# A change to a kernel

A Trainium2 kernel in raw Bass. Each change is traced through the code before it is run; then its result is given, and at the end why.

## The inputs

From the reference program:

~~~python
kernel_name = 'mk_adj_resnorm_d2_adj_r2_c3e8ef'
_drawn_inputs = setup_inputs
def setup_inputs(seed: int=0):
    np.random.seed(seed)
    _w = jnp.asarray
    def _rec_inputs():
        import jax
        import jax.numpy as jnp
        _gk = jax.random.key(seed)
        x = -0.000929 + 1 * jax.random.normal(jax.random.fold_in(_gk, 1), (8192, 128), jnp.float32)
        _a = jax.random.bernoulli(jax.random.fold_in(_gk, 2), 0.000244141, (8192, 8192))
        _a = jnp.logical_or(_a, jnp.swapaxes(_a, -1, -2))
        _a = jnp.logical_or(_a, jnp.eye(8192, dtype=bool))
        _af = _a.astype(jnp.float32)
        _af = _af * jax.random.uniform(jax.random.fold_in(_gk, 3), (8192, 8192), jnp.float32, 0.05, 1)
        adj = _af
        return (x, adj)
    x, adj = _rec_inputs()
    def _L0_gnn_setup():
        import jax, jax.numpy as jnp
        import numpy as np
        OVERFLOW_MARGIN = 1e-08
        N, D, OUT = (4096, 128, 128)
        key = jax.random.key(seed)
        k1, k2, k3 = jax.random.split(key, 3)
        values = jax.random.normal(k1, (N, D), dtype=jnp.float32)
        adjacency = jax.random.uniform(k2, (N, N), dtype=jnp.float32)
        W = jax.random.normal(k3, (D, OUT), dtype=jnp.float32) * 0.05
        b = jnp.zeros((OUT,), dtype=jnp.float32)
        return {'values': values, 'adjacency': adjacency, 'W': W, 'b': b}
    _L0_gnn_all = _L0_gnn_setup()
    _L0_gnn_in = {k: v for k, v in _L0_gnn_all.items() if k in ('W', 'b')}
    del _L0_gnn_all
    def _L1_gnn_setup():
        import jax, jax.numpy as jnp
        import numpy as np
        N = 8192
        C = 128
        F = 128
        key = jax.random.key(seed)
        k1, k2, k3, k4 = jax.random.split(key, 4)
        X = jax.random.normal(k1, (N, C), dtype=jnp.float32)
        adj = jax.random.uniform(k2, (N, N), dtype=jnp.float32)
        W = jax.random.normal(k3, (C, F), dtype=jnp.float32) * 0.05
        b = jax.random.normal(k4, (F,), dtype=jnp.float32) * 0.05
        return {'X': X, 'adj': adj, 'W': W, 'b': b}
    _L1_gnn_all = _L1_gnn_setup()
    _L1_gnn_in = {k: v for k, v in _L1_gnn_all.items() if k in ('W', 'b')}
    del _L1_gnn_all
    return {'x': x, 'adj': adj, 'L0_gnn_W': _L0_gnn_in['W'], 'L0_gnn_b': _L0_gnn_in['b'], 'L1_gnn_W': _L1_gnn_in['W'], 'L1_gnn_b': _L1_gnn_in['b']}
def setup_inputs(seed=0):
    import zlib
    import numpy as np
    out = dict(_drawn_inputs(seed))
    spreads = {'L0_gnn_b': (0.0, 0.1)}
    factors = {}
    for name, (base, spread) in spreads.items():
        noise = np.random.default_rng([zlib.crc32(name.encode()), seed]).standard_normal(out[name].shape)
        drawn = base * np.exp(spread * noise) if base else spread * noise
        out[name] = jnp.asarray(drawn.astype(out[name].dtype))
    for name, factor in factors.items():
        out[name] = (out[name] * factor).astype(out[name].dtype)
    return out
~~~

## The kernel

This version passes the check below. Parts that the changes do not touch are left out, as marked.

~~~python
from contextlib import ExitStack
import concourse.bass as bass
from concourse import mybir
P = 128
N = 8192
T = 512
Q = T // P
NB = N // T
TILE = Q * T
HALF = TILE // 2
HQ = Q // 2
NEAR = [3] * NB
FAR_PARTS = 4
OWN_SLOTS = 3
LENT1_SLOTS = 16
LENT3_SLOTS = 6
RING = 4
MORE = 2
AHEAD = {1: 0, 2: 0, 3: 1}
BANKS = 6
SCALE_LAG = 1
SPLIT_LAG = 2
TURN_EVERY, TURN1_LAG, FEATURES1_LAG = 2, 3, 1
ROWS3 = [r for k in range(NB // 2) for r in (NB - 1 - k, k)]
ALU = mybir.AluOpType
ACT = mybir.ActivationFunctionType
AX = mybir.AxisListType
F32 = mybir.dt.float32
F32R = mybir.dt.float32r
def held(j):
    return min(j, NEAR[j])
def early(i, j):
    return i + held(j) >= j
def far_width(i):
    return T * len([j for j in range(i, NB) if not early(i, j)])
def far_pieces(i, t):
    width, out = far_width(i), []
    for q in range(Q):
        first, last = max(q * width, t * TILE), min((q + 1) * width, (t + 1) * TILE)
        if first < last:
            out.append((q, t - q * width // TILE, first - t * TILE, last - t * TILE))
    return out
def row_order(i):
    left = [(1, i, j) for j in range(i)]
    wait = [(1, i, j) for j in range(i, NB) if early(i, j)]
    far = [(0, i, t) for t in range(far_width(i) // T)]
    spread = sorted([((k + 0.5) / len(left), e) for k, e in enumerate(left)] +
                    [((k + 0.5) / len(far), e) for k, e in enumerate(far)])
    return [e for _, e in spread] + wait
def up(i):
    return NB - 1 - i
class Plan:
    def __init__(self):
        self.loads = [e for i in range(NB) for e in row_order(i)]
        self.loads += [(2, i, j) for i in reversed(range(NB - 1)) for j in reversed(range(i + 1, NB))]
        self.loads += [(3, i, j) for i in ROWS3 for j in reversed(range(i + 1))]
        number = {key: n for n, key in enumerate(self.loads)}
        self.takes, self.pe_before = [], {}
        needs, order = [], []
        def take(sweep, i, j, layers, scaled=False):
            n = number[(sweep, i, j)]
            late = NB * (j + 1) + SCALE_LAG
            needs.append(max(n, min(late, NB * NB - 1) if scaled else 0, needs[-1] if needs else 0))
            order.append(max(n, late if scaled else 0, order[-1] if order else 0))
            self.takes.append((n, i, j, layers))
        def scaled_takes(i):
            for k in range(held(i) + 1):
                take(1, i - k, i, (0,), scaled=True)
        for i in range(NB):
            done = i == 0
            for j in range(i):
                if not done and (number[(1, i, j)] > i * NB + SCALE_LAG or j == i - 1):
                    scaled_takes(i - 1)
                    done = True
                take(1, i, j, (0,))
            self.pe_before.setdefault(len(self.takes), []).extend([("features0", i), ("degree", i)])
        scaled_takes(NB - 1)
        for sweep, i, j in self.loads[NB * NB:]:
            take(sweep, i, j, (0, 1) if sweep == 2 and not early(i, j) else (1,))
        self.end = len(self.takes)
        self.needs = needs
        self.group = []
        first, self.last = {}, {}
        for u, (n, i, j, layers) in enumerate(self.takes):
            of = {}
            for layer in layers:
                kind = ("early0" if early(i, j) else "late0") if layer == 0 else ("right1" if j > i else "left1")
                g = of[layer] = (kind, i)
                first.setdefault(g, u)
                self.last[g] = u
            self.group.append(of)
        self.first = first
        feature_needed = {}
        for u, (_, i, j, layers) in enumerate(self.takes):
            if 1 in layers:
                feature_needed.setdefault(j, u)
        self.late_rows = [i for i in reversed(range(NB)) if ("late0", i) in first]
        self.turn0, self.turn1, self.features1 = {}, {}, {}
        before = -TURN_EVERY
        for i in reversed(range(NB)):
            end = self.last[("late0", i) if i in self.late_rows else ("early0", i)]
            need = feature_needed[i]
            before = self.turn0[i] = min(max(end + 2, before + TURN_EVERY), need)
            self.turn1[i] = min(before + TURN1_LAG, need)
            self.features1[i] = min(self.turn1[i] + FEATURES1_LAG, need)
        self.empty = {g: u + 1 for g, u in self.last.items()}
        for i in range(NB):
            if i not in self.late_rows:
                self.empty[("early0", i)] = max(self.turn0[i] - 1, self.last[("early0", i)] + 1)
        self.turn_out = {}
        for m, i in enumerate(ROWS3):
            g = ("left1", i)
            if m >= 2:
                self.empty[g] = max(self.empty[g], self.turn_out[ROWS3[m - 2]])
            self.turn_out[i] = self.empty[g] + 1
            if m >= 1:
                self.turn_out[i] = max(self.turn_out[i], self.turn_out[ROWS3[m - 1]] + 2)
        for table, kind in ((self.turn0, "turn0"), (self.turn1, "turn1"), (self.features1, "features1")):
            for i in reversed(range(NB)):
                self.pe_before.setdefault(min(table[i], self.end), []).append((kind, i))
        for i in ROWS3:
            self.pe_before.setdefault(min(self.turn_out[i], self.end), []).append(("turn_out", i))
        self.bank, self.bank_turn = {}, {}
        ends, used = [-1] * BANKS, [0] * BANKS
# ... lines 125 to 130 left out
        lo_order = []
        for u, (n, i, j, layers) in enumerate(self.takes):
            key = (order[u] + SPLIT_LAG, 0.3)
            lo_order.append(max(key, lo_order[-1] if lo_order else key))
        self.take_of = {n: u for u, (n, _, _, _) in enumerate(self.takes)}
        last_late0 = max(self.last[g] for g in self.last if g[0] == "late0")
        self.lent_again = last_late0
        self.natives = len([u for u in self.takes if self.loads[u[0]][0] == 1])
        holds = [None] * (OWN_SLOTS + LENT1_SLOTS + LENT3_SLOTS)
        self.slot, self.held_before = [], []
        for n, (sweep, i, j) in enumerate(self.loads):
# ... lines 142 to 146 left out
            def free_at(s):
                m = holds[s]
                if m is None:
                    return -1 if s < OWN_SLOTS + LENT1_SLOTS else needs[last_late0]
                if m not in self.take_of:
                    return m
                return needs[self.take_of[m]]
# ... lines 154 to 158 left out
        self.buffer, self.half_before, where = [], [], {}
        for u, (n, _, _, _) in enumerate(self.takes):
            sweep = self.loads[n][0]
            ring = [(0, b) for b in range(RING)] + ([(sweep, b) for b in range(MORE)] if sweep == 3 else [])
            for half in range(2):
                if u < self.natives:
                    self.buffer.append(None)
                    self.half_before.append(None)
                    continue
                first_use = 2 * self.natives - 1, 2 * last_late0 + 1
                b = min(ring, key=lambda b: where.get(b, first_use[b[0] == 3]))
                self.buffer.append(b)
                self.half_before.append(where.get(b, first_use[b[0] == 3]))
                where[b] = 2 * u + half
        self.landings, seen = [], [0] * len(holds)
        self.summed, self.far_summed, total, far_total = [], [], 0, 0
        for n, (sweep, i, j) in enumerate(self.loads):
# ... lines 176 to 182 left out
        def ahead(k, sub):
            return k + AHEAD[self.loads[self.takes[k][0]][0]] if sub and k < self.end else k
        def hi_key(k, sub):
            k = ahead(k, sub)
            return (order[k], 0.25, k, sub) if k < self.end else (inf, 0, k, sub)
        def lo_key(k, sub):
            k = ahead(k, sub)
            return (*lo_order[k], k, sub) if k < self.end else (inf, 0, k, sub)
        act, dve, pool = [], [], []
        for u in range(self.natives, self.end):
            act.append((hi_key(u, 0), "high", u))
            dve.append((lo_key(u, 0), "low", u))
        for n in range(NB * NB):
            if self.loads[n][0] == 1:
                dve.append(((n, 0, 0, 0), "sum", n))
            else:
                act.append(((n, 0, 0, 0), "far", n))
        self.splits = [j for j in reversed(range(NB)) if any(not early(i, j) for i in range(j))]
        for j in self.splits:
            at = number[(2, max(i for i in range(j) if not early(i, j)), NB - 1)] - 2
            act.append(((at, 0.2, 0, 0), "split_high", j))
            dve.append(((at + SPLIT_LAG, 0.31, 0, 0), "split_low", j))
        for i in range(NB):
            row = NB * (i + 1)
            dve.append(((row - 1, 0.4, 0, 0), "fold", i))
            dve.append(((row, 0.1, 0, 0), "take_degree", i))
            act.append(((row, 0.15, 0, 0), "root", i))
            dve.append(((row + SCALE_LAG, 0.2, 0, 0), "make_scale", i))
            dve.append(((row + SCALE_LAG, 0.21, 0, 0), "features0", i))
        for g in self.last:
            k = self.empty[g]
            (act if g[0] in ("early0", "right1") else dve).append(
                ((hi_key if g[0] in ("early0", "right1") else lo_key)(k, 1), "empty_" + g[0], g[1]))
            if g[0] == "right1" or (g[0] == "early0" and g[1] in self.late_rows):
                pool.append(((k, 2, 0), "store_" + g[0], g[1]))
        for i in reversed(range(NB)):
            k0, k1, k2 = self.turn0[i], self.turn1[i], self.features1[i]
            split = min(k0 + 1, k1)
            dve.append((lo_key(k0, 3), "add_x", i))
            act.append((hi_key(split, 4), "root_x1", i))
            dve.append((lo_key(split, 5), "make_x1", i))
            act.append((hi_key(k1, 6), "x1_columns", i))
            act.append((hi_key(k2, 7), "features1_high", i))
            dve.append((lo_key(k2, 8), "features1_low", i))
            pool.append(((split, 5, 0), "store_x1", i))
            free = self.turn0[i + 2] if i + 2 < NB else self.first[("early0", NB - 1)]
            if i + 2 >= NB:
                free = self.last[("early0", NB - 1)] - 1
            pool.append(((max(k0 - 5, free), 9, up(i)), "load_x", i))
        for m, i in enumerate(ROWS3):
            k = self.turn_out[i]
            dve.append((lo_key(k, 3), "add_x1", i))
            act.append((hi_key(k + 1, 4), "root_out", i))
            dve.append((lo_key(k + 1, 5), "make_out", i))
            pool.append(((k + 1, 5, 0), "store_out", i))
            free = self.turn_out[ROWS3[m - 2]] if m >= 2 else self.features1[0]
            pool.append(((max(self.empty[("left1", i)] - 6, free), 9, m), "load_x1", i))
        self.act = [e[1:] for e in sorted(act)]
        self.dve = [e[1:] for e in sorted(dve)]
        self.pool = [e[1:] for e in sorted(pool)]
    def nth(self, engine, kinds):
        return {(kind, i): m for m, (kind, i) in enumerate(e for e in engine if e[0] in kinds)}
def gnn_kernel(
    nc: bass.Bass,
    x_rows: bass.AP,
# ... lines 248 to 257 left out
):
    plan = Plan()
    loads, takes, end = plan.loads, plan.takes, plan.end
    SLOTS = OWN_SLOTS + LENT1_SLOTS + LENT3_SLOTS
    with ExitStack() as ctx:
        def sem(name):
            return ctx.enter_context(nc.semaphore(name))
        top = [-(-nc.sbuf_base // 64) * 64]
        def at(offset, name, shape, dtype=F32):
            return nc.alloc_sbuf_tensor_at(name, shape, dtype, offset=offset)
        def take_bytes(nbytes):
            offset = top[0]
            top[0] += -(-nbytes // 64) * 64
            return offset
        def put(name, shape, dtype=F32):
            nbytes = 4
            for d in shape[1:]:
                nbytes *= d
            return at(take_bytes(nbytes), name, shape, dtype)
# ... lines 277 to 283 left out
        low_ring = {0: at(ring_at + RING * HALF * 4, "low0", [P, RING, HALF], F32R)}
        own = put("own", [P, OWN_SLOTS, TILE])
        lent1 = at(feat0_at + feats, "lent1", [P, LENT1_SLOTS, TILE])
        lent3 = at(feat0_at, "lent3", [P, LENT3_SLOTS, TILE])
# ... lines 288 to 303 left out
        x1_t = at(scratch + 24 * T, "x1_t", [P, T])
        y_t = at(scratch + 24 * T, "y_t", [P, 2, T])
        w_sb = put("w_sb", [P, P])
        b_sb = put("b_sb", [P, P])
        ident = put("ident", [P, P])
        ident_r = put("ident_r", [P, P], F32R)
        ones = put("ones", [P, 1])
        scale = put("scale", [P, NB, 2, Q])
        far_parts = put("far_parts", [P, NB, Q, FAR_PARTS])
        far = put("far", [P, Q])
        deg = put("deg", [P, 2, Q])
        root = put("root", [P, 2, Q])
        inv = put("inv", [P, 2, Q])
        margin = put("margin", [P, 2, Q])
        stats = put("stats", [P, Q, 6])
        moments = put("moments", [P, Q, 2])
        var = put("var", [P, Q])
        sdev = put("sdev", [P, Q])
        rstd = put("rstd", [P, Q])
        def raw(n):
            s = plan.slot[n]
            if s < OWN_SLOTS:
                return own[:, s, :]
            s -= OWN_SLOTS
            return lent1[:, s, :] if s < LENT1_SLOTS else lent3[:, s - LENT1_SLOTS, :]
        def high(m):
            ring, b = plan.buffer[m]
            return high_ring[ring][:, b, :]
        def low(m):
            ring, b = plan.buffer[m]
            return low_ring[ring][:, b, :]
        acc = [ctx.enter_context(nc.psum_tensor(f"acc{b}", [P, T], F32)) for b in range(BANKS)]
        turned = ctx.enter_context(nc.psum_tensor("turned", [P, T], F32))
        mixed = ctx.enter_context(nc.psum_tensor("mixed", [P, T], F32))
# ... lines 338 to 357 left out
        degree_done = sem("degree_done")
        deg_ready = sem("deg_ready")
        root_ready = sem("root_ready")
        scale_ready = sem("scale_ready")
        feat0_ready = sem("feat0_ready")
        split_ready = sem("split_ready")
        staged = sem("staged")
        sums_stored = [sem(f"sums_stored{r}") for r in range(2)]
        sums0_ready = sem("sums0_ready")
        turn0_done = sem("turn0_done")
        h_ready = sem("h_ready")
        var_ready = sem("var_ready")
        sdev_ready = sem("sdev_ready")
        x1_ready = sem("x1_ready")
        turn1_done = sem("turn1_done")
        x1_t_ready = sem("x1_t_ready")
        mixed1_done = sem("mixed1_done")
        feat1_high_ready = sem("feat1_high_ready")
        feat1_ready = sem("feat1_ready")
        x1_stored = sem("x1_stored")
        y_t_ready = sem("y_t_ready")
        turn_out_done = sem("turn_out_done")
        z_ready = sem("z_ready")
        out_ready = sem("out_ready")
        out_stored = [sem(f"out_stored{r}") for r in range(2)]
        dve_step = sem("dve_step")
        norm = plan.nth(plan.dve, ("make_x1", "make_out"))
        stage_at = plan.nth([e for e in plan.act if e[0] == "empty_right1" or
                             (e[0] == "empty_early0" and e[1] in plan.late_rows)],
                            ("empty_early0", "empty_right1"))
        third = {i: m for m, i in enumerate(ROWS3)}
        def ring_of_x(i):
            r = up(i) % 2
            loaded = sum(16 * (2 if k in plan.late_rows else 1) for k in range(i, NB) if up(k) % 2 == r)
            return r, loaded
        def ring_of_x1(i):
            r = third[i] % 2
            before = ring_of_x(0 if up(0) % 2 == r else 1)[1]
            loaded = sum(16 * (2 if k != NB - 1 else 1) for k in ROWS3[:third[i] + 1] if third[k] % 2 == r)
            return r, before + loaded
        block = ctx.enter_context(nc.Block())
        @block.sync
        def _(sp):
            sp.dma_start(w_sb[:, :], w0).then_inc(const_landed, 16)
            sp.dma_start(b_sb[:, :], b0.partition_broadcast(P)).then_inc(const_landed, 16)
            for n, (sweep, i, j) in enumerate(loads):
# ... lines 404 to 407 left out
                m = plan.held_before[n]
                if m is not None:
                    if loads[m][0] == 0:
                        sp.wait_ge(far_summed, plan.far_summed[m])
# ... lines 412 to 416 left out
                elif plan.slot[n] >= OWN_SLOTS + LENT1_SLOTS:
                    sp.wait_ge(halves_used, 2 * plan.lent_again + 2)
                source = adj_far[plan.far_summed[n] - 1] if sweep == 0 else adj_tiles[i, j]
                sp.dma_start(raw(n), source).then_inc(tile_landed[plan.slot[n]], 16)
        @block.gpsimd
        def _(pool):
            nc.gpsimd.memset(ident[:, :], 0.0).then_inc(zeroed, 1)
            pool.wait_ge(zeroed, 1)
            nc.gpsimd.affine_select(out=ident[:, :], in_=ident[:, :], compare_op=ALU.not_equal, fill=1.0,
                                    base=0, pattern=[[-1, P]], channel_multiplier=1).then_inc(ident_ready, 1)
            pool.wait_ge(ident_ready, 1)
            nc.gpsimd.tensor_copy(ident_r[:, :], ident[:, :]).then_inc(ident_ready, 1)
            def stored(layer, i):
                m = stage_at[("empty_right1" if layer else "empty_early0", i)]
                pool.wait_ge(sums_stored[m % 2], 16 * (m // 2 + 1))
            for kind, i in plan.pool:
                if kind in ("store_early0", "store_right1"):
                    m = stage_at[(kind.replace("store", "empty"), i)]
                    pool.wait_ge(staged, m + 1)
                    pool.dma_start(sums_rows[int(kind == "store_right1"), i], stage[:, m % 2, :])\
                        .then_inc(sums_stored[m % 2], 16)
                elif kind == "load_x":
                    r, _ = ring_of_x(i)
                    if i >= NB - 2:
                        pool.wait_ge(scale_ready, NB)
                        if i == NB - 1:
                            pool.dma_start(w_sb[:, :], w1).then_inc(const1_landed, 16)
                            pool.dma_start(b_sb[:, :], b1.partition_broadcast(P)).then_inc(const1_landed, 16)
                    else:
                        pool.wait_ge(h_ready, up(i) - 1)
                    pool.dma_start(x_in[:, r], x_rows[i]).then_inc(x_landed[r], 16)
                    if i in plan.late_rows:
                        stored(0, i)
                        pool.wait_ge(turn0_done, up(i) - 1)
# ... lines 451 to 475 left out
        def _(pe):
            for u in range(end + 1):
                for kind, i in plan.pe_before.get(u, []):
                    if kind == "features0":
                        if i == 0:
# ... lines 481 to 496 left out
                    elif kind == "turn0":
                        if i == NB - 1:
                            pe.wait_ge(ident_ready, 2)
                            pe.wait_ge(deg_ready, NB)
                        else:
                            pe.wait_ge(h_ready, up(i))
# ... lines 503 to 547 left out
                if u < plan.natives:
# ... lines 549 to 551 left out
                    for q in range(Q):
                        mm = nc.tensor.matmul(bank, feat0[:, j * Q + q, :], raw(n)[:, q * T:(q + 1) * T],
                                              start=(u == plan.first[g] and q == 0),
                                              stop=(u == plan.last[g] and q == Q - 1))
                        if q % HQ == HQ - 1:
                            mm.then_inc(halves_used, 1)
                    continue
                for half in range(2):
                    a_high, a_low = high(2 * u + half), low(2 * u + half)
                    pe.wait_ge(low_ready, 2 * (u - plan.natives) + half + 1)
                    if half == 1 and u == plan.last.get(("left1", i)):
                        bank = acc[plan.bank[("left1", i)]]
                        for q in range(Q):
# ... lines 565 to 568 left out
                    for layer in layers:
                        g = plan.group[u][layer]
                        for c in range(HQ):
                            q = half * HQ + c
                            chunk = slice(c * T, (c + 1) * T)
                            f_high, f_low = (f[layer][:, j * Q + q, :] for f in (feat_high, feat_low))
# ... lines 575 to 577 left out
                            mm = nc.tensor.matmul(bank, f_low, a_high[:, chunk], start=False,
                                                  stop=(u == plan.last[g] and q == Q - 1))
                    mm.then_inc(halves_used, 1)
        @block.scalar
        def _(act):
            for kind, i in plan.act:
                if kind == "high":
                    n = takes[i][0]
                    act.wait_ge(tile_landed[plan.slot[n]], 16 * plan.landings[n])
                    if i == plan.natives:
                        act.wait_ge(tile_summed, plan.summed[-1])
                        act.wait_ge(far_summed, plan.far_summed[-1])
                    for half in range(2):
                        m = 2 * i + half
                        act.wait_ge(halves_used, plan.half_before[m] + 1)
                        nc.scalar.copy(high(m), raw(n)[:, half * HALF:(half + 1) * HALF])\
                            .then_inc(high_ready, 1)
                elif kind == "far":
# ... lines 596 to 598 left out
                    _, r, t = loads[i]
                    for q, k, first, past in far_pieces(r, t):
                        piece = raw(i)[:, first:past]
                        ins = nc.scalar.activation(piece, piece, ACT.Copy, accum_out=far_parts[:, r, q, k:k + 1])
                    ins.then_inc(far_summed, 1)
                elif kind == "split_high":
                    if i == plan.splits[0]:
                        act.wait_ge(halves_used, 2 * plan.natives)
                        act.wait_ge(tile_summed, plan.summed[-1])
                        act.wait_ge(far_summed, plan.far_summed[-1])
                    nc.scalar.copy(feat_high[0][:, i * Q:(i + 1) * Q, :], feat0[:, i * Q:(i + 1) * Q, :])\
                        .then_inc(split_high_ready, 1)
                elif kind == "root":
                    act.wait_ge(deg_ready, i + 1)
                    nc.scalar.activation(root[:, :, :], deg[:, :, :], ACT.Sqrt).then_inc(root_ready, 1)
                elif kind in ("empty_early0", "empty_right1"):
                    g = (kind[6:], i)
                    b = plan.bank[g]
                    act.wait_ge(halves_used, 2 * plan.last[g] + 2)
                    if (kind, i) in stage_at:
                        m = stage_at[(kind, i)]
                        if m >= 2:
                            act.wait_ge(sums_stored[m % 2], 16 * (m // 2))
                        nc.scalar.copy(stage[:, m % 2, :], acc[b][:, :]).then_inc(bank_emptied[b], 1)
                        act.wait_ge(bank_emptied[b], plan.bank_turn[g] + 1)
                        act.sem_inc(staged, 1)
                    else:
                        if i >= NB - 2:
                            act.wait_ge(scale_ready, NB)
                        else:
                            act.wait_ge(turn0_done, up(i) - 1)
                        nc.scalar.copy(sums_in[:, up(i) % 2, :], acc[b][:, :]).then_inc(bank_emptied[b], 1)
                        act.wait_ge(bank_emptied[b], plan.bank_turn[g] + 1)
                        act.sem_inc(sums0_ready, 1)
                elif kind in ("root_x1", "root_out"):
                    act.wait_ge(var_ready, norm[(kind.replace("root", "make"), i)] + 1)
                    nc.scalar.activation(sdev[:, :], var[:, :], ACT.Sqrt).then_inc(sdev_ready, 1)
                elif kind == "x1_columns":
                    act.wait_ge(turn1_done, up(i) + 1)
                    nc.scalar.copy(x1_t[:, :], mixed[:, :]).then_inc(x1_t_ready, 1)
                elif kind == "features1_high":
                    act.wait_ge(mixed1_done, up(i) + 1)
                    for q in range(Q):
                        ins = nc.scalar.activation(feat_high[1][:, i * Q + q, :], mixed_q[:, q, :], ACT.Copy,
                                                   scale=scale[:, i, 1, q:q + 1])
                    ins.then_inc(feat1_high_ready, 1)
        @block.vector
        def _(dve):
            taken = [0]
            def then(ins):
                taken[0] += 1
                ins.then_inc(dve_step, 1)
                dve.wait_ge(dve_step, taken[0])
            nc.vector.memset(margin[:, 1, :], 0.0)
            nc.vector.memset(margin[:, 0, :], 1e-8)
            nc.vector.memset(far_parts[:, :, :, :], 0.0)
            nc.vector.memset(ones[:, :], 1.0).then_inc(consts_ready, 1)
            dve.wait_ge(consts_ready, 1)
            def heron(dst, square, guess):
                then(nc.vector.tensor_scalar(guess, guess, 1e-30, None, ALU.max))
                then(nc.vector.reciprocal(dst, guess))
                then(nc.vector.tensor_tensor(dst, dst, square, ALU.mult))
                then(nc.vector.tensor_tensor(dst, dst, guess, ALU.add))
            def moments_of_h():
                for q in range(Q):
                    ins = nc.vector.bn_stats(stats[:, q, :], h[:, q, :])
                then(ins)
                for q in range(Q):
                    ins = nc.vector.bn_aggr(moments[:, q, :], stats[:, q, :])
                then(ins)
                nc.vector.tensor_scalar(var[:, :], moments[:, :, 1], 1e-5, None, ALU.add).then_inc(var_ready, 1)
            def normalise(m, dst, done):
                dve.wait_ge(sdev_ready, m + 1)
                heron(rstd[:, :], var[:, :], sdev[:, :])
                then(nc.vector.tensor_scalar(rstd[:, :], rstd[:, :], 0.5, None, ALU.mult))
                then(nc.vector.reciprocal(rstd[:, :], rstd[:, :]))
                for q in range(Q):
                    ins = nc.vector.tensor_scalar(dst[:, q, :], h[:, q, :], moments[:, q, 0:1], rstd[:, q:q + 1],
                                                  ALU.subtract, ALU.mult)
                ins.then_inc(done, 1)
            in_row = 0
            for kind, i in plan.dve:
                if kind == "low":
                    n = takes[i][0]
                    for half in range(2):
                        m = 2 * i + half
                        dve.wait_ge(high_ready, m - 2 * plan.natives + 1)
                        nc.vector.tensor_tensor(low(m), raw(n)[:, half * HALF:(half + 1) * HALF],
                                                high(m).bitcast(F32), ALU.subtract).then_inc(low_ready, 1)
                elif kind == "sum":
# ... lines 689 to 693 left out
                    else:
                        dve.wait_ge(tile_summed, plan.summed[i] - 1)
                        ins = nc.vector.tensor_tensor(run[:, :], run[:, :], raw(i), ALU.add)
                    ins.then_inc(tile_summed, 1)
                    in_row += 1
                elif kind == "fold":
                    in_row = 0
                    dve.wait_ge(tile_summed, plan.summed[NB * (i + 1) - 1])
                    then(nc.vector.tensor_tensor(run[:, :HALF], run[:, :HALF], run[:, HALF:], ALU.add))
                    if i > 0:
                        dve.wait_ge(degree_done, i)
                    nc.vector.tensor_tensor(rowsum[:, :], run[:, :T], run[:, T:HALF], ALU.add).then_inc(row_folded, 1)
                elif kind == "take_degree":
                    dve.wait_ge(degree_done, i + 1)
                    if i > 0:
                        dve.wait_ge(root_ready, i)
                        dve.wait_ge(scale_ready, i)
                    dve.wait_ge(far_summed, plan.far_summed[NB * (i + 1) - 1])
                    then(nc.vector.tensor_reduce(far[:, :], far_parts[:, i, :, :], AX.X, ALU.add))
                    nc.vector.tensor_tensor(deg[:, 0, :], turned[:, 0:Q], far[:, :], ALU.add)
                    nc.vector.scalar_tensor_tensor(out=deg[:, 1, :], in0=turned[:, 0:Q], scalar=1.0, in1=far[:, :],
                                                   op0=ALU.add, op1=ALU.add).then_inc(deg_ready, 1)
                elif kind == "make_scale":
                    dve.wait_ge(mixed0_done, i + 1)
                    if i > 0:
                        dve.wait_ge(feat0_ready, i)
                    for q in range(Q):
                        ins = nc.vector.tensor_tensor(biased[:, q, :], mixed_q[:, q, :], b_sb[:, :], ALU.add)
                    ins.then_inc(mixed0_used, 1)
                    dve.wait_ge(root_ready, i + 1)
                    heron(inv[:, :, :], deg[:, :, :], root[:, :, :])
                    then(nc.vector.scalar_tensor_tensor(out=inv[:, :, :], in0=inv[:, :, :], scalar=0.5,
                                                        in1=margin[:, :, :], op0=ALU.mult, op1=ALU.add))
                    nc.vector.reciprocal(scale[:, i, :, :], inv[:, :, :]).then_inc(scale_ready, 1)
                elif kind == "features0":
                    dve.wait_ge(scale_ready, i + 1)
                    for q in range(Q):
                        ins = nc.vector.tensor_scalar(feat0[:, i * Q + q, :], biased[:, q, :],
                                                      scale[:, i, 0, q:q + 1], None, ALU.mult)
                    ins.then_inc(feat0_ready, 1)
                elif kind == "split_low":
                    k = plan.splits.index(i)
                    dve.wait_ge(split_high_ready, k + 1)
                    rows = slice(i * Q, (i + 1) * Q)
                    nc.vector.tensor_tensor(feat_low[0][:, rows, :], feat0[:, rows, :],
                                            feat_high[0][:, rows, :].bitcast(F32), ALU.subtract).then_inc(split_ready, 1)
                elif kind == "empty_late0":
                    g = ("late0", i)
                    b, (r, loaded) = plan.bank[g], ring_of_x(i)
                    dve.wait_ge(halves_used, 2 * plan.last[g] + 2)
                    dve.wait_ge(x_landed[r], loaded)
                    nc.vector.tensor_tensor(sums_in[:, r, :], sums_in[:, r, :], acc[b][:, :], ALU.add)\
                        .then_inc(bank_emptied[b], 1)
                    dve.wait_ge(bank_emptied[b], plan.bank_turn[g] + 1)
                    dve.sem_inc(sums0_ready, 1)
                elif kind == "add_x":
# ... lines 750 to 754 left out
                    for q in range(Q):
                        ins = nc.vector.scalar_tensor_tensor(
                            out=h[:, q, :], in0=turned_q[:, q, :], scalar=scale[:, i, 0, q:q + 1],
                            in1=x_in[:, r, q, :], op0=ALU.mult, op1=ALU.add)
                    ins.then_inc(h_ready, 1)
                    dve.wait_ge(h_ready, up(i) + 1)
                    moments_of_h()
                elif kind == "make_x1":
                    if i < NB - 1:
                        dve.wait_ge(turn1_done, up(i))
                        dve.wait_ge(x1_stored, 16 * up(i))
                    normalise(norm[(kind, i)], x1, x1_ready)
                elif kind == "features1_low":
                    dve.wait_ge(feat1_high_ready, up(i) + 1)
                    for q in range(Q):
                        ins = nc.vector.scalar_tensor_tensor(
                            out=feat_low[1][:, i * Q + q, :], in0=mixed_q[:, q, :], scalar=scale[:, i, 1, q:q + 1],
                            in1=feat_high[1][:, i * Q + q, :].bitcast(F32), op0=ALU.mult, op1=ALU.subtract)
                    ins.then_inc(feat1_ready, 1)
                elif kind == "empty_left1":
                    g = ("left1", i)
                    b, m, (r, loaded) = plan.bank[g], third[i], ring_of_x1(i)
                    dve.wait_ge(halves_used, 2 * plan.last[g] + 2)
                    if m >= 2:
                        dve.wait_ge(turn_out_done, m - 1)
                    if i == NB - 1:
                        ins = nc.vector.tensor_copy(y_t[:, r, :], acc[b][:, :])
                    else:
                        dve.wait_ge(x_landed[r], loaded)
                        ins = nc.vector.tensor_tensor(y_t[:, r, :], acc[b][:, :], sums_in[:, r, :], ALU.add)
                    ins.then_inc(bank_emptied[b], 1)
                    dve.wait_ge(bank_emptied[b], plan.bank_turn[g] + 1)
                    dve.sem_inc(y_t_ready, 1)
                elif kind == "add_x1":
# ... lines 789 to 802 left out
                    nc.vector.scalar_tensor_tensor(out=h[:, :, :], in0=z[:, :, :], scalar=0.0,
                                                   in1=x_in[:, r], op0=ALU.max, op1=ALU.add).then_inc(z_ready, 1)
                    dve.wait_ge(z_ready, 2 * m + 2)
                    moments_of_h()
                elif kind == "make_out":
# ... lines 808 to 810 left out
                    else:
                        for r in range(2):
                            dve.wait_ge(sums_stored[r], 16 * len([k for k in stage_at.values() if k % 2 == r]))
                    normalise(norm[(kind, i)], o[:, m % 2], out_ready)
def kernel(x, adj, L0_gnn_W, L0_gnn_b, L1_gnn_W, L1_gnn_b):
# ... lines 816 to 832 left out
    args = [nc.dram_tensor(name, a.shape, F32, kind="ExternalInput").ap() for name, a in arrays.items()]
    args.append(nc.dram_tensor("out_rows", (NB, P, Q, P), F32, kind="ExternalOutput").ap())
    args.append(nc.dram_tensor("x1_rows", (NB, P, Q, P), F32, kind="Internal").ap())
    args.append(nc.dram_tensor("sums_rows", (2, NB, P, T), F32, kind="Internal").ap())
# ... lines 837 to 841 left out
~~~

## The check

Each version is built for the chip and then run in the instruction-level simulator with its race detector on. The run must end, and the outputs must be finite and agree with the reference within bounds. A version can fail by a data race, a semaphore race, a deadlock, NaN or inf, wrong values, a read of memory that it has not written, or a refusal by the build. The simulator fills memory that was never written with NaN and refuses most reads of bytes that still belong to an earlier tile.

## Change 1, to the kernel above

~~~diff
--- before.py
+++ after.py
@@ -55,7 +55,7 @@
         self.loads += [(2, i, j) for i in reversed(range(NB - 1)) for j in reversed(range(i + 1, NB))]
         self.loads += [(3, i, j) for i in ROWS3 for j in reversed(range(i + 1))]
         number = {key: n for n, key in enumerate(self.loads)}
-        self.takes, self.pe_before = [], {}
+        self.takes, self.pe_before, self.degree_at = [], {}, []
         needs, order = [], []
         def take(sweep, i, j, layers, scaled=False):
             n = number[(sweep, i, j)]
@@ -74,6 +74,7 @@
                     done = True
                 take(1, i, j, (0,))
             self.pe_before.setdefault(len(self.takes), []).extend([("features0", i), ("degree", i)])
+            self.degree_at.append(len(self.takes))
         scaled_takes(NB - 1)
         for sweep, i, j in self.loads[NB * NB:]:
             take(sweep, i, j, (0, 1) if sweep == 2 and not early(i, j) else (1,))
@@ -206,7 +207,7 @@
             row = NB * (i + 1)
             dve.append(((row - 1, 0.4, 0, 0), "fold", i))
             dve.append(((row, 0.1, 0, 0), "take_degree", i))
-            act.append(((row, 0.15, 0, 0), "root", i))
+            pool.append(((self.degree_at[i], 0, 0), "root", i))
             dve.append(((row + SCALE_LAG, 0.2, 0, 0), "make_scale", i))
             dve.append(((row + SCALE_LAG, 0.21, 0, 0), "features0", i))
         for g in self.last:
@@ -219,7 +220,7 @@
             k0, k1, k2 = self.turn0[i], self.turn1[i], self.features1[i]
             split = min(k0 + 1, k1)
             dve.append((lo_key(k0, 3), "add_x", i))
-            act.append((hi_key(split, 4), "root_x1", i))
+            pool.append(((split, 4, 0), "rstd_x1", i))
             dve.append((lo_key(split, 5), "make_x1", i))
             act.append((hi_key(k1, 6), "x1_columns", i))
             act.append((hi_key(k2, 7), "features1_high", i))
@@ -227,12 +228,12 @@
             pool.append(((split, 5, 0), "store_x1", i))
             free = self.turn0[i + 2] if i + 2 < NB else self.first[("early0", NB - 1)]
             if i + 2 >= NB:
-                free = self.last[("early0", NB - 1)] - 1
+                free = max(self.last[("early0", NB - 1)] - 1, self.degree_at[NB - 1])
             pool.append(((max(k0 - 5, free), 9, up(i)), "load_x", i))
         for m, i in enumerate(ROWS3):
             k = self.turn_out[i]
             dve.append((lo_key(k, 3), "add_x1", i))
-            act.append((hi_key(k + 1, 4), "root_out", i))
+            pool.append(((k + 1, 4, 0), "rstd_out", i))
             dve.append((lo_key(k + 1, 5), "make_out", i))
             pool.append(((k + 1, 5, 0), "store_out", i))
             free = self.turn_out[ROWS3[m - 2]] if m >= 2 else self.features1[0]
@@ -313,12 +314,13 @@
         far = put("far", [P, Q])
         deg = put("deg", [P, 2, Q])
         root = put("root", [P, 2, Q])
+        half = put("half", [P, 2, Q])
+        minus_half = put("minus_half", [P, Q])
         inv = put("inv", [P, 2, Q])
         margin = put("margin", [P, 2, Q])
         stats = put("stats", [P, Q, 6])
         moments = put("moments", [P, Q, 2])
         var = put("var", [P, Q])
-        sdev = put("sdev", [P, Q])
         rstd = put("rstd", [P, Q])
         def raw(n):
             s = plan.slot[n]
@@ -367,7 +369,8 @@
         turn0_done = sem("turn0_done")
         h_ready = sem("h_ready")
         var_ready = sem("var_ready")
-        sdev_ready = sem("sdev_ready")
+        rstd_ready = sem("rstd_ready")
+        powers_ready = sem("powers_ready")
         x1_ready = sem("x1_ready")
         turn1_done = sem("turn1_done")
         x1_t_ready = sem("x1_t_ready")
@@ -426,6 +429,9 @@
                                     base=0, pattern=[[-1, P]], channel_multiplier=1).then_inc(ident_ready, 1)
             pool.wait_ge(ident_ready, 1)
             nc.gpsimd.tensor_copy(ident_r[:, :], ident[:, :]).then_inc(ident_ready, 1)
+            nc.gpsimd.memset(half[:, :, :], 0.5).then_inc(powers_ready, 1)
+            nc.gpsimd.memset(minus_half[:, :], -0.5).then_inc(powers_ready, 1)
+            pool.wait_ge(powers_ready, 2)
             def stored(layer, i):
                 m = stage_at[("empty_right1" if layer else "empty_early0", i)]
                 pool.wait_ge(sums_stored[m % 2], 16 * (m // 2 + 1))
@@ -435,6 +441,12 @@
                     pool.wait_ge(staged, m + 1)
                     pool.dma_start(sums_rows[int(kind == "store_right1"), i], stage[:, m % 2, :])\
                         .then_inc(sums_stored[m % 2], 16)
+                elif kind == "root":
+                    pool.wait_ge(deg_ready, i + 1)
+                    nc.gpsimd.tensor_tensor(root[:, :, :], deg[:, :, :], half[:, :, :], ALU.pow).then_inc(root_ready, 1)
+                elif kind in ("rstd_x1", "rstd_out"):
+                    pool.wait_ge(var_ready, norm[(kind.replace("rstd", "make"), i)] + 1)
+                    nc.gpsimd.tensor_tensor(rstd[:, :], var[:, :], minus_half[:, :], ALU.pow).then_inc(rstd_ready, 1)
                 elif kind == "load_x":
                     r, _ = ring_of_x(i)
                     if i >= NB - 2:
@@ -608,9 +620,6 @@
                         act.wait_ge(far_summed, plan.far_summed[-1])
                     nc.scalar.copy(feat_high[0][:, i * Q:(i + 1) * Q, :], feat0[:, i * Q:(i + 1) * Q, :])\
                         .then_inc(split_high_ready, 1)
-                elif kind == "root":
-                    act.wait_ge(deg_ready, i + 1)
-                    nc.scalar.activation(root[:, :, :], deg[:, :, :], ACT.Sqrt).then_inc(root_ready, 1)
                 elif kind in ("empty_early0", "empty_right1"):
                     g = (kind[6:], i)
                     b = plan.bank[g]
@@ -630,9 +639,6 @@
                         nc.scalar.copy(sums_in[:, up(i) % 2, :], acc[b][:, :]).then_inc(bank_emptied[b], 1)
                         act.wait_ge(bank_emptied[b], plan.bank_turn[g] + 1)
                         act.sem_inc(sums0_ready, 1)
-                elif kind in ("root_x1", "root_out"):
-                    act.wait_ge(var_ready, norm[(kind.replace("root", "make"), i)] + 1)
-                    nc.scalar.activation(sdev[:, :], var[:, :], ACT.Sqrt).then_inc(sdev_ready, 1)
                 elif kind == "x1_columns":
                     act.wait_ge(turn1_done, up(i) + 1)
                     nc.scalar.copy(x1_t[:, :], mixed[:, :]).then_inc(x1_t_ready, 1)
@@ -654,11 +660,6 @@
             nc.vector.memset(far_parts[:, :, :, :], 0.0)
             nc.vector.memset(ones[:, :], 1.0).then_inc(consts_ready, 1)
             dve.wait_ge(consts_ready, 1)
-            def heron(dst, square, guess):
-                then(nc.vector.tensor_scalar(guess, guess, 1e-30, None, ALU.max))
-                then(nc.vector.reciprocal(dst, guess))
-                then(nc.vector.tensor_tensor(dst, dst, square, ALU.mult))
-                then(nc.vector.tensor_tensor(dst, dst, guess, ALU.add))
             def moments_of_h():
                 for q in range(Q):
                     ins = nc.vector.bn_stats(stats[:, q, :], h[:, q, :])
@@ -668,10 +669,7 @@
                 then(ins)
                 nc.vector.tensor_scalar(var[:, :], moments[:, :, 1], 1e-5, None, ALU.add).then_inc(var_ready, 1)
             def normalise(m, dst, done):
-                dve.wait_ge(sdev_ready, m + 1)
-                heron(rstd[:, :], var[:, :], sdev[:, :])
-                then(nc.vector.tensor_scalar(rstd[:, :], rstd[:, :], 0.5, None, ALU.mult))
-                then(nc.vector.reciprocal(rstd[:, :], rstd[:, :]))
+                dve.wait_ge(rstd_ready, m + 1)
                 for q in range(Q):
                     ins = nc.vector.tensor_scalar(dst[:, q, :], h[:, q, :], moments[:, q, 0:1], rstd[:, q:q + 1],
                                                   ALU.subtract, ALU.mult)
@@ -721,9 +719,7 @@
                         ins = nc.vector.tensor_tensor(biased[:, q, :], mixed_q[:, q, :], b_sb[:, :], ALU.add)
                     ins.then_inc(mixed0_used, 1)
                     dve.wait_ge(root_ready, i + 1)
-                    heron(inv[:, :, :], deg[:, :, :], root[:, :, :])
-                    then(nc.vector.scalar_tensor_tensor(out=inv[:, :, :], in0=inv[:, :, :], scalar=0.5,
-                                                        in1=margin[:, :, :], op0=ALU.mult, op1=ALU.add))
+                    then(nc.vector.tensor_tensor(inv[:, :, :], root[:, :, :], margin[:, :, :], ALU.add))
                     nc.vector.reciprocal(scale[:, i, :, :], inv[:, :, :]).then_inc(scale_ready, 1)
                 elif kind == "features0":
                     dve.wait_ge(scale_ready, i + 1)
~~~

### Trace

1. Hunks in order.
- `Plan` gains `degree_at`, one take index per row.
- `root` moves from the act list to the pool list at `(degree_at[i], 0, 0)`.
- `root_x1` and `root_out` become pool entries `rstd_x1` at `(split, 4, 0)` and `rstd_out` at `(k + 1, 4, 0)`.
- `load_x` of rows 15 and 14 takes `free = max(..., degree_at[NB - 1])`.
- SBUF gains `half` [P,2,Q] and `minus_half` [P,Q] and loses `sdev`.
- `sdev_ready` goes; `rstd_ready` and `powers_ready` come.
- GpSimd gains two memsets with a wait, and two `pow` instructions.
- ScalarE loses both Sqrt branches.
- VectorE loses `heron`, the 0.5 multiply and the reciprocal in `normalise`, and the heron chain in `make_scale`.

2. Arithmetic. Before, root ≈ sqrt(deg), dst = deg/root + root, and inv = 0.5·dst + margin. Now root = deg^0.5 and inv = root + margin: the same value, margin 1e-8 for layer 0 and 0 for layer 1. `rstd` was 1/(0.5·(var/sdev + sdev)); now it is var^-0.5. `adj` has its diagonal set with weights at least 0.05, so deg ≥ 0.05; var has 1e-5 added. No zero or negative base reaches `pow`. Finite and equal.

3. Operands. `root`, `deg` and `half` are all [P,2,Q] F32 in SBUF; `rstd`, `var` and `minus_half` are [P,Q] F32 in SBUF. No PSUM operand reaches GpSimd, which the Trainium skill's PSUM page forbids. The Trainium skill does not say whether `pow` is accepted there as a two-tensor op; no printed rule refuses it.

4. Names. Does `half = put("half", ...)` collide with `for half in range(2)`? The loops in `gnn_kernel` sit inside the `pe`, `act` and `dve` functions, where `half` is local. The pool function shows no assignment to `half`, so it closes over the tensor. Part of that function is left out.

5. First writes. `half` and `minus_half` are memset, each adding 1 to `powers_ready`; `pool.wait_ge(powers_ready, 2)` needs both and precedes the plan loop. `margin` is written before `consts_ready`, which the DVE waits for. `rstd` is now written only on GpSimd.

6. Space: `half` 32 → 64 bytes, `minus_half` 16 → 64, `sdev` −64. Growth is 64 bytes; the full total depends on left-out offsets.

7. Is `root`/`deg` raced? Pool waits `deg_ready` i+1. For row 1, `take_degree` waits `root_ready` 1 and `scale_ready` 1 before writing `deg`, so the pool read is done. Pool writes `root` for row 1 only after `deg_ready` 2, which follows `scale_ready` 1, hence after the add that read root 0. Row 15: the same with 15 and 16. Ordered.

8. Is `rstd`/`var` raced? Normalise m waits `rstd_ready` m+1, so the pool read of `var` is complete before the next `moments_of_h` writes it. Pool writes `rstd` m+1 after `var_ready` m+2, given by a VectorE instruction behind all four `tensor_scalar` reads of normalise m; the skill's PSUM page gives that queue as strict FIFO, and the increment fires on completion. Between them stand `h_ready` or `z_ready` and the `then` waits. The count order agrees: splits fall in strictly rising order by row, and `turn_out` rises by at least 2.

9. Removed waits. Heron's `then` waits stood behind its writes of `dst` and `guess`. In `make_scale`, `inv` is written with `then` before the reciprocal. `biased` is read by `features0` after `scale_ready` i+1. `h` and `moments` were waited for in `add_x` and `moments_of_h`. On ScalarE the `deg_ready` and `var_ready` waits go. `split_high` still waits `halves_used` 2·natives, which implies feat0 was read by PE, and `features1_high` waits `mixed1_done`, which follows x1 and so every scale. Nothing rested on the removed waits alone.

10. Pool queue in sweep 1: can a store block a root? `NEAR` is 3, so the early0 group of row i (i ≤ 11 are the late rows) ends with take (1, i, i+3), inside `scaled_takes(i+3)`, run during row i+4. Example row 0: its last take needs feat0 of row 3, hence root 3, at `degree_at[3]`, ahead in the queue. `store_early0` 0 comes before root 4. It needs ScalarE to empty the bank at `order[last+1]`, which lies within row 4's loads (n < 80). `make_scale` 4 on VectorE is keyed at 81, so row 4's sums are already issued. ScalarE's ring wait for stage m needs store m−2, two rows earlier. No cycle.

11. Row 15: let D = `degree_at[15]`. `scaled_takes(15)` begins at D, so the last early0 take of row 15 is D and the old `free` was D−1. `load_x` waits `scale_ready` 16, which now needs root 15 on the same queue; at D−1 it would stand in front of root (D,0,0). The `max` puts it at (D,9,·), behind the root. Closed for rows 15 and 14 alike.

12. Sweep 2. natives = D+4. `turn0`: row 15 at D+2, 14 at D+4, 13 at D+6, 12 at D+8, 11 at D+12. `rstd_x1` 15 is at (D+3,4), 14 at (D+5,4), 13 at (D+7,4). `load_x` 13 at (D+2,9) waits `h_ready` 1: `add_x` 15, which needs no rstd. `load_x` 12 at (D+4,9) waits `h_ready` 2: `add_x` 14, behind `make_x1` 15, whose rstd is earlier at D+3. `load_x` 11 at (D+7,9) waits `h_ready` 3 and `turn0_done` 3; rstd 14 at D+5 is earlier. Each load depends on an earlier rstd.

13. `store_right1` i, at last+1: its last take (2, i, i+1) is `feature_needed[i+1]`, so rstd of row i+1 has a split no greater than that take and stands before the store. Conversely, does an rstd behind a store starve it? VectorE stops in `make_x1` at `lo_key(split,5)`, after the lows of all takes below split. The store with key ≤ split needs those lows and other VectorE entries that also stand ahead of that `make_x1`. No cycle.

14. Sweep 3: `rstd_out` is one place ahead of `store_out`. `load_x1` for m may stand at (`turn_out[m−2]`, 9), before `rstd_out` of m−2 at +1. Its waits are in the left-out part; if they are satisfied by `add_x1` of m−2 no cycle arises. `store_x1` 0 comes before `features1[0]`, the earliest first load. `make_out` for m = 0 waits for all `sums_stored`, issued by the pool ahead of it.

15. Weighing. No fault was found. The riskiest new access is pool's `rstd` write against VectorE reads, closed by `pool.wait_ge(var_ready, norm[...] + 1)`. The riskiest ordering, `load_x` 15 against root 15, is closed by `max(..., self.degree_at[NB - 1])`. Residual risk is the build's view of `pow` and the left-out `load_x1` waits. The forecast is a pass.

Verdict before the run: it passes the check (chance of passing: 82 in 100).

### Result

The version passed the check. It also gave the right result on a Trainium2 chip.

## Why change 1 passed

A near version deadlocked:

~~~text
DeadlockException: Deadlock detected!
simulate(): machine quiescent with 11 timeline(s) still parked — deadlock:
  Core 0: DVE waits for PL, PL waits for DVE.
  Core 0: DVE is stuck at I-11086 (TensorTensor, kernel.py:722): root_ready (Sem151) is 15 and must be >= 16. PL I-1367 (TensorTensor, kernel.py:446) would add 1, but comes 4 instructions after I-1361, where PL is stuck.
  Core 0: PL is stuck at I-1361 (DMACopy, kernel.py:455): scale_ready (Sem152) is 15 and must be >= 16. DVE I-11088 (Reciprocal, kernel.py:723) would add 1, but comes 1 instruction after I-11086, where DVE is stuck.
[cut]
~~~

From that version to this one:

~~~diff
--- before.py
+++ after.py
@@ -229,5 +229,5 @@
             free = self.turn0[i + 2] if i + 2 < NB else self.first[("early0", NB - 1)]
             if i + 2 >= NB:
-                free = self.last[("early0", NB - 1)] - 1
+                free = max(self.last[("early0", NB - 1)] - 1, self.degree_at[NB - 1])
             pool.append(((max(k0 - 5, free), 9, up(i)), "load_x", i))
         for m, i in enumerate(ROWS3):
~~~

The riskiest place is the GpSimd queue around the last row. `load_x` for rows 15 and 14 begins with `pool.wait_ge(scale_ready, NB)`. Before the change that wait was safe, because `root` ran on ScalarE and VectorE could reach `scale_ready` 16 without any GpSimd instruction behind that wait. Change 1 puts `root` on the queue that waits.

The order follows from the sort keys. There are 178 sweep-1 takes and `degree_at[15]` is 174. The last early0 take of row 15 is also 174, so the old `free` was 173. `load_x` for both rows then sorted at (173, 9, ·), ahead of `root` 15 at (174, 0, 0).

The near version shows the result. PL stops at I-1361, with `scale_ready` 15 where 16 is needed. DVE stops at I-11086, with `root_ready` 15 where 16 is needed. The increment that DVE needs comes from PL I-1367, behind the stuck DMA. The message names both halves of the cycle.

`max(..., self.degree_at[NB - 1])` moves the loads to (174, 9, ·), behind the root. The rule comes from the code and the message: GpSimd issues its entries in plan order, so a wait there cannot precede an instruction on the same queue that the wait needs.

`pow` on GpSimd was accepted, and the result was also right on the chip.

The trace in hindsight. The forecast was right. Step 11 decided it: it placed the old loads at D−1 in front of root (D,0,0) and closed that with the `max`, which is the cycle the near version ran into.

Step 12 ends with false words: "Each load depends on an earlier rstd". `load_x` 13 waits only for `h_ready` 1, from `add_x` 15, which needs no rstd; the first load that depends on one is `load_x` 12.

The run settles whether `pow` is accepted on GpSimd and whether the left-out `load_x1` waits in step 14 form a cycle: they do not. Steps 4 and 14 rested partly on left-out lines, including the condition above the `sums_stored` waits in `make_out`.

To carry over. When an instruction moves onto another engine's queue, list every wait already on that queue and check that none placed ahead of it needs, through other engines, the increment the moved instruction gives. Compare the sort keys at the last row, where a wait for the full count can fall one place too early.
